# A change to a kernel

A Trainium2 kernel in raw Bass. Each change is traced through the code before it is run; then its result is given, and at the end why.

## The kernel

This version passes the check below. Parts that the changes do not touch are left out, as marked.

~~~python
from contextlib import ExitStack
import concourse.bass as bass
from concourse import mybir
F32 = mybir.dt.float32
F32R = mybir.dt.float32r
U32 = mybir.dt.uint32
ALU = mybir.AluOpType
ACT = mybir.ActivationFunctionType
AX_X = mybir.AxisListType.X
P = 128
class Group:
    def __init__(self, q, r):
        self.q, self.r, self.g = q, r, 4 * r + q
        self.first = isinstance(r, int) and r == 0
    def known(self):
        return isinstance(self.r, int)
    def at_least(self, n):
        return not self.known() or self.g >= n
    def before(self, n):
        return not self.known() or self.g < n
class Chunk:
    def __init__(self, n, j, ex):
        self.n, self.j, self.ex = n, j, ex
        self.tiles = 1 if isinstance(n, int) and n == 0 else ex.FE // P
# ... lines 25 to 31 left out
    def before(self, t):
        if t:
            return self, t - 1
        if isinstance(self.n, int) and self.n == 0:
            return None
        return Chunk(self.n - 1, 1 - self.j, self.ex), self.ex.NT - 1
    def piece(self, tile, i):
        return tile[:, i, 0:self.ex.KC * self.width] if i < 2 else tile[:, i, 0:self.tiles * self.ex.D]
class Experts:
    TERMS = ((0, 0), (1, 0), (0, 1))
    def __init__(self, sem, yn_t, ws, we, w_raw, w_split, g_ps, u_ps):
        self.NE, self.D, self.FE = we[0].shape
        self.FS = ws[0].shape[1]
        self.KC = self.D // P
        self.SPAN = 512
        self.NT = yn_t.shape[3] // self.SPAN
        self.HALF = self.FS % self.FE
        self.yn_t, self.ws, self.we = yn_t, ws, we
        self.w_raw, self.w_split, self.g_ps, self.u_ps = w_raw, w_split, g_ps, u_ps
        self.w_loaded = [sem(f"w_loaded{i}") for i in range(2)]
        self.w_hi_done = sem("w_hi_done")
        self.w_lo_done = sem("w_lo_done")
        self.g_done, self.u_done = sem("g_done"), sem("u_done")
    def load_weights(self, sp, c, kind, at):
        if kind == "shared":
            cols = bass.ds(at, c.width)
            gate, up, down = self.ws[0][:, cols], self.ws[1][:, cols], self.ws[2][cols, :]
        else:
            gate, up, down = (w[at] for w in self.we)
        if not (isinstance(c.n, int) and c.n < 2):
            sp.wait_ge(self.w_lo_done, 3 * c.n - 3)
        for i, src in enumerate((gate, up)):
            sp.dma_start(c.piece(self.w_raw[c.j], i).rearrange("p (k f) -> p k f", k=self.KC),
                         src.rearrange("(k p) f -> p k f", p=P)).then_inc(self.w_loaded[c.j], 16)
        sp.dma_start(c.piece(self.w_raw[c.j], 2).rearrange("p (k d) -> p k d", d=self.D),
                     down.rearrange("(k p) d -> p k d", p=P)).then_inc(self.w_loaded[c.j], 16)
    def upper_weights(self, act, c, i):
        act.activation(c.piece(self.w_split[c.j][:, 0], i), c.piece(self.w_raw[c.j], i), ACT.Copy).then_inc(self.w_hi_done, 1)
# ... lines 70 to 73 left out
    def first_products(self, pe, c, t, f, piece):
        i = c.slot(t, f)
        dst, done = ((self.g_ps, self.g_done), (self.u_ps, self.u_done))[piece]
        n = 0
        for k in range(self.KC):
            for a, b in self.TERMS:
                w = c.piece(self.w_split[c.j][:, a], piece).rearrange("p (k f) -> p k f", k=self.KC)
                mm = pe.matmul(dst[i], w[:, k, f * P:(f + 1) * P], self.yn_t[:, b, k, t * self.SPAN:(t + 1) * self.SPAN],
                               start=(n == 0), stop=(n == 3 * self.KC - 1))
                n += 1
        mm.then_inc(done, 1)
def gated_block(nc, x, ctx_in, g_xattn, g_ffn, w_router, w_gate, w_up, w_down, ws_gate, ws_up, ws_down, w_eg, out):
    B, TOK, D = x.shape
    NE, _, FE = w_gate.shape
    FS = ws_gate.shape[1]
    HEADS = 8
    HD = TOK // HEADS
    HG = 4
    GR = HG * HD
    NG = B * HEADS // HG
    KC = D // P
    SCALE = float(HD) ** -0.5
    EPS = 1e-5
    ROWS = 3 * HD
    PAD = 96
    TOP = 4
    NCOL = NE + 1
    assert TOK == P and D == 512 and KC == 4 and HG * 32 == P and NG == 32 and FE == 256 and TOP == KC
    with ExitStack() as whole:
        def sem(name):
            return whole.enter_context(nc.semaphore(name))
        def held(stack, name, shape, dt=F32):
# ... lines 106 to 112 stand in the diff
            early_stacks = [held(place_of_weights, f"stack{i}", [P, HG, D], F32R) for i in range(4)]
        w_raw = held(whole, "w_raw0", [P, 3, KC * FE])
        w_split = held(whole, "w_split0", [P, 2, 3, KC * FE], F32R)
        score_ps = whole.enter_context(nc.psum_tensor("score_ps", [P, 2, 2, D], F32))
        attn = ExitStack()
        whole.enter_context(attn)
        sb = lambda name, shape, dt=F32: held(attn, name, shape, dt)
        ps = lambda name, shape, dt=F32: attn.enter_context(nc.psum_tensor(name, shape, dt))
        q_stack = early_stacks[0::2] + [sb(f"q_stack{i}", [P, HG, D], F32R) for i in (2, 3)]
        k_stack = early_stacks[1::2] + [sb(f"k_stack{i}", [P, HG, D], F32R) for i in (2, 3)]
        probs = sb("probs", [P, 2, HG, D])
        v_rows = [sb(f"v_rows{i}", [GR, D]) for i in range(2)]
        v_t = [sb(f"v_t{i}", [P, KC, HG, 32]) for i in range(2)]
        maxima = [sb(f"maxima{i}", [P, 4 * HG]) for i in range(2)]
        max_hi = sb("max_hi", [4 * HG, P], F32R)
        max_lo = sb("max_lo", [4 * HG, P], F32R)
        o_sb = sb("o_sb", [P, D])
        recip = sb("recip", [P, KC, HG, 1])
        attn_t = sb("attn_t", [P, KC, TOK])
# ... lines 132 to 139 stand in the diff
        mean_var = [sb(f"mean_var{i}", [P, 2]) for i in range(2)]
        var_eps = [sb(f"var_eps{i}", [P, 1]) for i in range(2)]
        rstd = [sb(f"rstd{i}", [P, 1]) for i in range(2)]
        bn2 = sb("bn2", [P, 6])
        mean_var2 = sb("mean_var2", [P, 2])
        var_eps2 = sb("var_eps2", [P, 1])
        rstd2 = sb("rstd2", [P, 1])
        x_in, k_in = ([y_all[:, b * D:(b + 1) * D] for b in (B - n, B - n + 1)] for n in (2, 4))
        place = lambda a, b: yn_t[:, a, :, b * TOK:(b + 1) * TOK]
        q_hi, k_hi = ([place(0, b) for b in (B - n, B - n + 1)] for n in (2, 4))
        q_lo, k_lo = ([place(1, b) for b in (B - n, B - n + 1)] for n in (2, 4))
        neg_one = y_all[0:2, 0:HG * D]
        in_chunks = lambda tile: tile.rearrange("p (k t) -> p k t", k=KC)
        flat = lambda tile: tile[:, :, :].rearrange("p k t -> p (k t)")
        ex = Experts(sem, yn_t, (ws_gate, ws_up, ws_down), (w_gate, w_up, w_down),
                     w_raw=[w_raw], w_split=[w_split],
                     g_ps=[score_ps[:, i, 0, :] for i in range(2)], u_ps=[score_ps[:, i, 1, :] for i in range(2)])
# ... lines 157 to 160 left out
        m_ps = ps("m_ps", [P, D])
        halves = {n: nc.dram_tensor(f"{n}_dram", (B, HEADS, HD, D), F32, kind="Internal").ap()
                  for n in ("q_hi", "q_lo", "k_hi", "k_lo")}
        s_const, s_setup, s_small, s_tanh = sem("s_const"), sem("s_setup"), sem("s_small"), sem("s_tanh")
        x_loaded = [sem(f"x_loaded{i}") for i in range(2)]
        k_loaded = [sem(f"k_loaded{i}") for i in range(2)]
        halves_stored = [sem(f"halves_stored{i}") for i in range(2)]
        bn_done, mv_done, ve_done, rstd_done, xn_done = (sem(n) for n in ("bn_done", "mv_done", "ve_done", "rstd_done", "xn_done"))
        q_hi_done, q_lo_done, k_hi_done, k_lo_done = (sem(n) for n in ("q_hi_done", "q_lo_done", "k_hi_done", "k_lo_done"))
        stack_loaded = [sem(f"stack_loaded{i}") for i in range(4)]
        max_rows = [sem(f"max_rows{i}") for i in range(4)]
        v_loaded = [sem(f"v_loaded{i}") for i in range(2)]
        res_loaded = [sem(f"res_loaded{i}") for i in range(2)]
        y_kept = [sem(f"y_kept{i}") for i in range(2)]
        sa_done = sem("sa_done")
        max_done = sem("max_done")
        vm_done = sem("vm_done")
        mhi_done, mlo_done, vt_done = sem("mhi_done"), sem("mlo_done"), sem("vt_done")
        sb_done = sem("sb_done")
        exp_done = sem("exp_done")
        pv_done = sem("pv_done")
        o_done = sem("o_done")
        ot_done, rc_done, norm_done = sem("ot_done"), sem("rc_done"), sem("norm_done")
# ... lines 184 to 190 stand in the diff
            return 2 * s.r - 1 if s.q == 1 else 2 * s.r
        def has_back(s):
            return s.q % 2 == 0 and s.at_least(2)
        def has_late(s):
            return s.q % 2 == 1 and s.at_least(3)
        def prepared(s):
            return s.q % 2 == 0 and s.before(NG - 4)
        def slots(eng, slot):
            for g in range(3):
                slot(Group(g, 0))
            with eng.Fori(0, 6) as i:
                for q in (3, 4, 5, 6):
                    slot(Group(q % 4, i + q // 4))
            for g in range(27, NG):
# ... lines 205 to 207 left out
        def _(sp):
# ... lines 209 to 214 left out
            def store_halves(b, j):
                for name, tile, done in (("k_hi", k_hi, k_hi_done), ("k_lo", k_lo, k_lo_done),
                                         ("q_hi", q_hi, q_hi_done), ("q_lo", q_lo, q_lo_done)):
                    sp.wait_ge(done, b + 1)
                    sp.dma_start(halves[name][b].rearrange("h e (k t) -> (h e) k t", k=KC),
# ... lines 220 to 222 left out
            def load_stack(i, b, half, stored):
                sp.wait_ge(halves_stored[half_of_pair(i)], stored)
                for stack, names in ((q_stack, ("q_hi", "q_hi", "q_lo")), (k_stack, ("k_hi", "k_lo", "k_hi"))):
                    for n, name in enumerate(names):
                        src = halves[name][b][half * HG:(half + 1) * HG].rearrange("h e d -> e h d")
                        sp.dma_start(stack[i][n * HD:(n + 1) * HD, :, :].bitcast(F32), src).then_inc(stack_loaded[i], 16)
# ... lines 229 to 246 left out
            def keep_y(b, j):
                sp.wait_ge(yn_done, b + 1)
                sp.dma_start(y_all[:, bass.ds(b * D, D)], x_res[j][:, :]).then_inc(y_kept[j], 16)
            def slot(s):
                if s.before(NG - 2):
                    sp.wait_ge(vm_done, s.g + 1)
                    load_values(s.g + 2, s.q % 2, 2 * s.r + s.q // 2 + 1, s.q % 2)
                if s.q % 2 == 0:
                    b, j = 2 * s.r + s.q // 2, s.q // 2
                    if s.at_least(4):
# ... lines 257 to 259 left out
                if s.before(NG - 1):
# ... lines 261 to 263 left out
                if s.q % 2 == 1 and s.before(NG - 5):
                    load_rows(2 * s.r + 3 + s.q // 2, (s.q // 2 + 1) % 2, True)
                if s.before(NG - 4):
                    sp.wait_ge(sb_done, 16 * s.g + 16)
                    load_stack(s.q, 2 * s.r + 2 + s.q // 2, s.q % 2, 64 * s.r + 128)
            slots(sp, slot)
            sp.wait_ge(sb_done, 16 * (NG - 2))
            ex.load_weights(sp, first_chunk, "shared", 0)
            for j in range(2):
                keep_y(B - 2 + j, j)
            for j in range(2):
                sp.wait_ge(y_kept[j], 16 * (B // 2))
        @block.gpsimd
        def _(pool):
# ... lines 278 to 290 stand in the diff
                pool.wait_ge(k_hi_done, b + 1)
                pool.tensor_tensor(k_lo[j], in_chunks(k_in[j]), k_hi[j].bitcast(F32), ALU.subtract).then_inc(k_lo_done, 1)
            def deviation(b, j):
                pool.wait_ge(ve_done, b + 1)
                pool.tensor_tensor(rstd[j][:, :], var_eps[j][:, :], expo[:, :], ALU.pow).then_inc(rstd_done, 1)
            def prepare(b, j, n):
                pool.wait_ge(k_loaded[j], 16 * n + 16)
                pool.wait_ge(halves_stored[j], 64 * n)
                deviation(b, j)
                pool.tensor_copy(k_hi[j], in_chunks(k_in[j])).then_inc(k_hi_done, 1)
                pool.wait_ge(rstd_done, b + 1)
# ... lines 302 to 314 left out
            def split_yn(b):
                at = bass.ds(b * TOK, TOK)
                pool.wait_ge(ynhi_done, b + 1)
                pool.tensor_tensor(yn_t[:, 1, :, at], yn32[:, :, :], yn_t[:, 0, :, at].bitcast(F32),
                                   ALU.subtract).then_inc(ynlo_done, 1)
            def slot(s):
                if prepared(s):
                    prepare(2 * s.r + 2 + s.q // 2, s.q // 2, s.r + 1)
                if has_late(s):
                    reciprocal_deviation(batch_late(s))
                    split_yn(batch_late(s))
            slots(pool, slot)
            for i in range(3):
                ex.lower_weights(pool, first_chunk, i)
            reciprocal_deviation(B - 1)
# ... lines 330 to 336 stand in the diff
                act.dma_start(k_stack[i][ROWS:PAD, :, :].bitcast(F32), zeros).then_inc(s_setup, 16)
                act.dma_start(k_stack[i][PAD:PAD + 2, :, :].bitcast(F32),
                              neg_one.rearrange("p (h d) -> p h d", h=HG)).then_inc(s_setup, 16)
            act.dma_start(w_r[:, :, 0:NE], w_router.rearrange("(k p) e -> p k e", p=P)).then_inc(s_small, 16)
            act.dma_start(w_r[:, :, NE:NCOL], w_eg.rearrange("(k p) e -> p k e", p=P),
                          allow_slow_non_contiguous=True).then_inc(s_small, 16)
            act.dma_start(g_raw[:, 0:1], g_xattn.partition_broadcast(P)).then_inc(s_small, 16)
            act.dma_start(g_raw[:, 1:2], g_ffn.partition_broadcast(P)).then_inc(s_small, 16)
            def upper_queries(b, j):
                act.wait_ge(xn_done, b + 1)
                act.activation(q_hi[j], xn[j][:, :, :], ACT.Copy).then_inc(q_hi_done, 1)
            for j in range(2):
                act.wait_ge(k_loaded[j], 16)
                act.activation(k_hi[j], in_chunks(k_in[j]), ACT.Copy).then_inc(k_hi_done, 1)
                upper_queries(j, j)
            act.wait_ge(s_small, 64)
            act.activation(tanh_g[:, :], g_raw[:, :], ACT.Tanh).then_inc(s_tanh, 1)
            act.wait_ge(s_setup, 16 * 12)
            def copy_out(g):
                act.wait_ge(pv_done, 4 * g + 4)
                act.wait_ge(ot_done, g)
# ... lines 358 to 364 stand in the diff
                for c in range(KC):
                    if c == 2 and has_late(s):
                        copy_yn(batch_late(s))
                    if c == 3 and prepared(s):
                        upper_queries(2 * s.r + 2 + s.q // 2, s.q // 2)
                    for j in range(HG):
                        n = 16 * s.g + HG * c + j
                        act.wait_ge(sb_done, n + 1)
                        if j == 0 and (c >= 2 or s.at_least(1)):
                            act.wait_ge(pv_done, 4 * s.g + c - 1)
                        act.activation(probs[:, c % 2, j, :], sb_ps[:, j % 2, :], ACT.Exp, scale=SCALE).then_inc(exp_done, 1)
                    if c == 0 and s.at_least(1):
# ... lines 377 to 381 left out
            copy_out(NG - 1)
# ... lines 383 to 385 left out
        def _(dve):
            def statistics(j, n):
                dve.wait_ge(x_loaded[j], 16 * n + 16)
                dve.bn_stats(bn[:, j, :], x_in[j]).then_inc(bn_done, 1)
            def first_variance(b, j):
                dve.bn_aggr(mean_var[j][:, :], bn[:, j, :]).then_inc(mv_done, 1)
                dve.wait_ge(mv_done, b + 1)
                dve.tensor_scalar(var_eps[j][:, :], mean_var[j][:, 1:2], EPS, None, ALU.add).then_inc(ve_done, 1)
            for j in range(2):
                statistics(j, 0)
                dve.wait_ge(bn_done, j + 1)
                first_variance(j, j)
                dve.wait_ge(rstd_done, j + 1)
                dve.tensor_scalar(flat(xn[j]), x_in[j], mean_var[j][:, 0:1], rstd[j][:, 0:1],
# ... lines 400 to 406 stand in the diff
                dve.wait_ge(sa_done, n + 1)
                if u == 0 and not (isinstance(g, int) and g < 2):
                    dve.wait_ge(vm_done, g - 1)
                dve.tensor_reduce(maxima[q % 2][:, 2 * u:2 * u + 2], sa_ps[:, u % 2, :, :], AX_X, ALU.max).then_inc(max_done, 1)
            def values_and_maxima(q, g):
                dve.wait_ge(vm_done, g + 1)
                if not (isinstance(g, int) and g == 0):
                    rows = max_rows[(q - 1) % 4]
                    dve.wait_ge(rows, 32 * ((g - 1) // 4 if isinstance(g, int) else rows_of(q, g)) + 32)
                dve.tensor_copy(max_hi[:, :], m_ps[0:4 * HG, 256:384]).then_inc(mhi_done, 1)
                dve.wait_ge(mhi_done, g + 1)
                dve.tensor_tensor(max_lo[:, :], m_ps[0:4 * HG, 256:384], max_hi[:, :].bitcast(F32), ALU.subtract).then_inc(mlo_done, 1)
                if not (isinstance(g, int) and g < 2):
                    dve.wait_ge(pv_done, 4 * g - 4)
                dve.tensor_copy(v_t[q % 2][:, :, :, 0:HD],
                                m_ps[:, 0:KC * GR].rearrange("p (k h e) -> p k h e", k=KC, h=HG)).then_inc(vt_done, 1)
# ... lines 423 to 425 left out
            def normalise(q, g):
                view = m_ps[:, :].rearrange("p (k h e) -> p k h e", k=KC, h=HG)
                dve.wait_ge(ot_done, g + 1)
                dve.reciprocal(recip[:, :, :, :], view[:, :, :, HD:HD + 1]).then_inc(rc_done, 1)
                if q % 2 == 0 and not (isinstance(g, int) and g == 0):
# ... lines 431 to 433 left out
                dve.tensor_tensor(dst, view[:, :, :, 0:HD], recip[:, :, :, :].to_broadcast([P, KC, HG, HD]),
                                  ALU.mult).then_inc(norm_done, 1)
            def batch_of(q, g):
                return g // 2 if isinstance(g, int) else r_of["batch"]
            def residual(b, j):
                dve.wait_ge(back_done, b + 1)
                dve.wait_ge(res_loaded[j], 16 * r_of["pair"] + 16)
                dve.scalar_tensor_tensor(out=x_res[j][:, :], in0=m_ps[:, :], scalar=tanh_g[:, 0:1], in1=x_res[j][:, :],
                                         op0=ALU.mult, op1=ALU.add).then_inc(y_done, 1)
                dve.wait_ge(y_done, b + 1)
                dve.bn_stats(bn2[:, :], x_res[j][:, :]).then_inc(bn2_done, 1)
            def variance(b):
                dve.bn_aggr(mean_var2[:, :], bn2[:, :]).then_inc(mv2_done, 1)
                dve.wait_ge(mv2_done, b + 1)
                dve.tensor_scalar(var_eps2[:, :], mean_var2[:, 1:2], EPS, None, ALU.add).then_inc(ve2_done, 1)
            def normed(b, j):
                dve.wait_ge(rstd2_done, b + 1)
                dve.wait_ge(ynt_done, b)
                dve.tensor_scalar(yn[:, :], x_res[j][:, :], mean_var2[:, 0:1], rstd2[:, 0:1],
                                  ALU.subtract, ALU.mult).then_inc(yn_done, 1)
# ... lines 454 to 463 stand in the diff
                if has_late(s):
                    r_of["pair"] = s.r - 1 if q == 1 else s.r
                    residual(batch_late(s), 1 if q == 1 else 0)
                    dve.wait_ge(bn2_done, batch_late(s) + 1)
                if prepared(s):
                    statistics(q // 2, s.r + 1)
                    dve.wait_ge(bn_done, 2 * s.r + q // 2 + 3)
                if s.before(NG - 1):
                    unit(q1, g + 1, 4)
                if prepared(s):
                    first_variance(2 * s.r + q // 2 + 2, q // 2)
                if has_late(s):
                    variance(batch_late(s))
                if s.before(NG - 1):
                    unit(q1, g + 1, 5)
                if has_late(s):
                    normed(batch_late(s), 1 if q == 1 else 0)
                if s.before(NG - 1):
                    unit(q1, g + 1, 6)
                if s.at_least(1):
                    r_of["batch"] = 2 * s.r + q // 2
                    normalise((q - 1) % 4, g - 1)
                if s.before(NG - 1):
                    unit(q1, g + 1, 7)
                if s.before(NG - 2):
                    unit(q2, g + 2, 0)
                if s.before(NG - 1):
                    r_of["now"] = s.r
                    values_and_maxima(q1, g + 1)
                if s.before(NG - 2):
                    unit(q2, g + 2, 1)
# ... lines 495 to 501 stand in the diff
                unit(0, 0, u)
            unit(1, 1, 0)
            unit(1, 1, 1)
            values_and_maxima(0, 0)
            unit(1, 1, 2)
            unit(1, 1, 3)
            slots(dve, slot)
            normalise(3, NG - 1)
            r_of["pair"] = B // 2 - 1
            residual(B - 1, 1)
            dve.wait_ge(bn2_done, B)
# ... lines 513 to 523 stand in the diff
                if u == 0 and half == 0:
                    pe.wait_ge(stack_loaded[i], 96 * r + 96)
                if half == 0 and not (isinstance(n, int) and n < 2):
                    pe.wait_ge(max_done, n - 1)
                at = (2 * (u % 2) + half) * P
                mm = pe.matmul(sa_ps[:, u % 2, half, :], q_stack[i][0:PAD, u // 2, at:at + P],
                               k_stack[i][0:PAD, u // 2, :], start=True, stop=True)
                if half == 1:
                    mm.then_inc(sa_done, 1)
            def scores_t(s, c, j):
                n = 16 * s.g + HG * c + j
                if c == 0 and j == 0:
                    pe.wait_ge(max_rows[s.q], 32 * s.r + 32)
                if not (isinstance(n, int) and n < 2):
# ... lines 538 to 540 left out
            def by_values(q, g, c):
                if c == 0:
                    pe.wait_ge(vt_done, g + 1)
                    if not (isinstance(g, int) and g == 0):
                        pe.wait_ge(o_done, g)
                pe.wait_ge(exp_done, 16 * g + 4 * c + 4)
                for j in range(HG):
                    mm = pe.matmul(o_ps[32 * j:32 * j + 32, :], v_t[q % 2][:, c, j, :], probs[:, c % 2, j, :],
                                   start=(c == 0), stop=(c == KC - 1))
                mm.then_inc(pv_done, 1)
            def values_and_maxima(q, g):
                pe.wait_ge(v_loaded[q % 2], 16 * half_of(q, g) + 16)
                pe.wait_ge(max_done, 8 * g + 8)
                pe.transpose(m_ps[0:4 * HG, 256:384], maxima[q % 2][:, :], ident[:, :])
                for c in range(KC):
                    mm = pe.transpose(m_ps[:, c * GR:(c + 1) * GR], v_rows[q % 2][:, c * P:(c + 1) * P], ident[0:GR, 0:GR])
                mm.then_inc(vm_done, 1)
            loop = {}
            def half_of(q, g):
                return g // 2 if isinstance(g, int) else loop["pair"]
            def outputs_t(g):
                pe.wait_ge(o_done, g + 1)
                for c in range(KC):
                    mm = pe.transpose(m_ps[:, c * P:(c + 1) * P], o_sb[:, c * P:(c + 1) * P], ident[:, :])
                mm.then_inc(ot_done, 1)
            def back(b):
                pe.wait_ge(norm_done, 2 * b + 2)
                for c in range(KC):
                    mm = pe.transpose(m_ps[:, c * P:(c + 1) * P], attn_t[:, c, :], ident[:, :])
                mm.then_inc(back_done, 1)
            def normed_t(b):
                pe.wait_ge(yn_done, b + 1)
# ... lines 573 to 583 stand in the diff
                for c in range(KC):
                    for j in range(HG):
                        scores_t(s, c, j)
                        u = 2 * c + j // 2 + (4 if c < 2 else -4)
                        if c < 2 and s.before(NG - 1):
                            scores(q1, g + 1, r + (q + 1) // 4, u, j % 2)
# ... lines 590 to 598 stand in the diff
                            outputs_t(g - 1)
                        if c == 2 and j == 1 and s.before(NG - 1):
                            if has_late(s):
                                pe.wait_ge(yn32_done, batch_late(s) + 1)
                            elif s.at_least(1):
                                pe.wait_ge(norm_done, g)
                            else:
                                pe.wait_ge(vt_done, 1)
                            loop["pair"] = pair_of(s)
                            values_and_maxima(q1, g + 1)
                        if c == 3 and j == 1 and has_back(s):
                            pe.wait_ge(vt_done, g + 2)
                            back(batch_back(s))
                    if c > 0:
                        by_values(q, g, c - 1)
                    elif s.at_least(1):
                        by_values((q - 1) % 4, g - 1, KC - 1)
# ... lines 616 to 625 stand in the diff
                for half in range(2):
                    scores(0, 0, 0, u, half)
            for u in range(2):
                for half in range(2):
                    scores(1, 1, 0, u, half)
            values_and_maxima(0, 0)
            for u in range(2, 4):
                for half in range(2):
                    scores(1, 1, 0, u, half)
            slots(pe, slot)
            by_values(3, NG - 1, KC - 1)
            pe.wait_ge(ex.w_lo_done, 1)
# ... lines 638 to 644 stand in the diff
            pe.wait_ge(norm_done, NG)
            back(B - 1)
            for piece in range(2):
# ... lines 648 to 657 stand in the diff
    TOP = 4
    NCOL = NE + 1
    NSH = ex.FS // FE
    NCH = 1 + NSH + NE
    assert HALF == P and NSH == 5 and FE == 2 * P and NT == 4 and TT == 4
    stack = whole.enter_context(ExitStack())
    sb = lambda name, shape, dt=F32: stack.enter_context(nc.sbuf_tensor(name, shape, dt))
    ps = lambda name, shape, dt=F32: stack.enter_context(nc.psum_tensor(name, shape, dt))
    ex.w_raw.append(sb("w_raw1", [P, 3, KC * FE]))
    ex.w_split.append(sb("w_split1", [P, 2, 3, KC * FE], F32R))
    w_raw, w_split, g_ps, u_ps = ex.w_raw, ex.w_split, ex.g_ps, ex.u_ps
    h_split = [sb(f"h_split{i}", [P, 2, 2, SPAN], F32R) for i in range(2)]
    th = [sb(f"th{i}", [P, SPAN]) for i in range(2)]
# ... lines 671 to 676 stand in the diff
    less = sb("less", [P, B, TOP])
    e_top = sb("e_top", [P, B, TOP])
    e_sum = sb("e_sum", [P, B, 1])
    e_rec = sb("e_rec", [P, B, 1])
    w_top = sb("w_top", [P, B, TOP])
    ids = sb("ids", [P, NE, B])
    hit = sb("hit", [P, NE, B])
    term = sb("term", [P, NE, B])
    scale = sb("scale", [P, NCOL, B])
    th_gate = sb("th_gate", [P, B])
    d_ps = [ps(f"d_ps{i}", [P, D]) for i in range(4)]
    w_loaded, w_hi_done, w_lo_done, g_done, u_done = ex.w_loaded, ex.w_hi_done, ex.w_lo_done, ex.g_done, ex.u_done
    s_ids, s_route, s_routed, s_etop, s_thg = sem("s_ids"), sem("s_route"), sem("s_routed"), sem("s_etop"), sem("s_thg")
# ... lines 690 to 695 stand in the diff
        one(Chunk(1, 1, ex), "shared", HALF)
        with eng.Fori(0, (NSH - 1) // 2) as i:
            for j in range(2):
                one(Chunk(2 * i + 2 + j, j, ex), "shared", (2 * i + 1 + j) * FE + HALF)
        with eng.Fori(0, NE // 2) as i:
            for j in range(2):
                one(Chunk(2 * i + 1 + NSH + j, j, ex), "expert", 2 * i + j)
    def chunks_ahead(eng, one):
        one(Chunk(0, 0, ex), (Chunk(1, 1, ex), 0))
        one(Chunk(1, 1, ex), (Chunk(2, 0, ex), 1))
        with eng.Fori(0, (NCH - 4) // 2) as i:
# ... lines 707 to 710 left out
    block = whole.enter_context(nc.Block())
    @block.sync
    def _(sp):
        def load(c, kind, at):
            if not (isinstance(c.n, int) and c.n == 0):
# ... lines 716 to 718 left out
        for t in range(NT - 1):
            sp.wait_ge(acc_done, 4 * (4 * (NCH - 1) + t) + 4)
            sp.dma_start(rows[:, t * TT:(t + 1) * TT, :],
                         y_all[:, t * TT * D:(t + 1) * TT * D].rearrange("p (b d) -> p b d", b=TT)).then_inc(out_stored, 16)
        for b in range(B - TT, B):
            sp.wait_ge(acc_done, 16 * (NCH - 1) + b + 1)
            sp.dma_start(out[b], y_all[:, b * D:(b + 1) * D]).then_inc(out_stored, 16)
        sp.wait_ge(out_stored, 16 * (NT - 1 + TT))
    @block.gpsimd
    def _(pool):
        pool.iota(ids[:, :, :], pattern=[[1, NE], [0, B]], base=0, channel_multiplier=0,
                  allow_small_or_imprecise_dtypes=True).then_inc(s_ids, 1)
        def hidden(c, following):
            for t in range(NT):
                for f in range(c.tiles):
                    pool.wait_ge(h_hi_done, c.tile(t, f) + 1)
                    pool.tensor_tensor(h_split[t % 2][:, 1, f, :], hid[c.slot(t, f)][:, :],
                                       h_split[t % 2][:, 0, f, :].bitcast(F32), ALU.subtract).then_inc(h_lo_done, 1)
                if t < 3 and following:
                    ex.lower_weights(pool, following[0], t)
# ... lines 739 to 745 stand in the diff
                if not (isinstance(c.n, int) and c.n < 2):
                    act.wait_ge(d_done, 16 * c.n - 16)
            ex.upper_weights(act, c, i)
        def hidden(c, following):
            for t in range(NT):
                for f in range(c.tiles):
                    y, i = c.tile(t, f), c.slot(t, f)
                    act.wait_ge(g_done, y + 1)
                    if not (isinstance(y, int) and y < 2):
                        act.wait_ge(gated_done, y - 1)
                    act.activation(th[i][:, :], g_ps[i], ACT.Tanh, scale=0.5).then_inc(th_done, 1)
                    act.wait_ge(hid_done, y + 1)
                    x = c.unit(t)
                    if not (isinstance(x, int) and x < 2):
                        act.wait_ge(d_done, 4 * x - 4)
# ... lines 761 to 766 stand in the diff
        chunks_ahead(act, hidden)
    @block.vector
    def _(dve):
        n_steps = [0]
        def step(ins):
# ... lines 772 to 777 stand in the diff
            step(dve.tensor_scalar(scale[:, NE, :], th_gate[:, :], tanh_g[:, 1:2], None, ALU.mult))
        def largest():
            for b in range(B):
                dve.max(top_v[:, b, :], logits[:, b, 0:NE]).then_inc(s_routed, 1)
            n_steps[0] += B
            dve.wait_ge(s_routed, n_steps[0])
            dve.tensor_tensor(less[:, :, :], top_v[:, :, 0:TOP], top_v[:, :, 0:1].to_broadcast([P, B, TOP]),
                              ALU.subtract).then_inc(s_route, 1)
        def places():
            for b in range(B):
                dve.max_index(top_i[:, b, :], top_v[:, b, :], logits[:, b, 0:NE]).then_inc(s_routed, 1)
# ... lines 789 to 791 left out
        def weights():
# ... lines 793 to 795 left out
            step(dve.tensor_scalar(e_rec[:, :, :], e_rec[:, :, :], tanh_g[:, 1:2], None, ALU.mult))
            step(dve.tensor_tensor(w_top[:, :, :], e_top[:, :, :], e_rec[:, :, :].to_broadcast([P, B, TOP]), ALU.mult))
            dve.wait_ge(s_ids, 1)
        def spread(ks):
            for k in ks:
                across = lambda t: t[:, :, k:k + 1].rearrange("p b o -> p o b").to_broadcast([P, NE, B])
                step(dve.tensor_tensor(hit[:, :, :], ids[:, :, :], across(top_f), ALU.is_equal))
                if k == 0:
                    step(dve.tensor_tensor(scale[:, 0:NE, :], hit[:, :, :], across(w_top), ALU.mult))
                else:
                    step(dve.tensor_tensor(term[:, :, :], hit[:, :, :], across(w_top), ALU.mult))
                    step(dve.tensor_tensor(scale[:, 0:NE, :], scale[:, 0:NE, :], term[:, :, :], ALU.add))
        def routing(n, t):
# ... lines 809 to 811 left out
            elif part == 3:
                places()
            elif part == 4:
                weights()
            elif part in (5, 6):
                spread((2 * part - 10, 2 * part - 9))
        def accumulate(c, t):
            x = c.unit(t)
            for i in range(TT):
                dve.wait_ge(d_done, 4 * x + i + 1)
                if i == 0 and t == 0:
                    dve.wait_ge(col_done, c.n + 1)
                if not (isinstance(x, int) and x < 4):
                    dve.wait_ge(acc_done, 4 * x + i - 15)
                y_b = y_all[:, (t * TT + i) * D:(t * TT + i + 1) * D]
                dve.scalar_tensor_tensor(out=y_b, in0=d_ps[i][:, :], scalar=col[c.j][:, t * TT + i:t * TT + i + 1],
                                         in1=y_b, op0=ALU.mult, op1=ALU.add).then_inc(acc_done, 1)
        def hidden(c, kind, at):
            src = scale[:, NE, :] if kind == "shared" else scale[:, bass.ds(at, 1), :].rearrange("p o b -> p (o b)")
            for t in range(NT):
                for f in range(c.tiles):
                    y, i = c.tile(t, f), c.slot(t, f)
                    dve.wait_ge(th_done, y + 1)
                    dve.scalar_tensor_tensor(out=gated[i][:, :], in0=th[i][:, :], scalar=1.0, in1=g_ps[i],
                                             op0=ALU.add, op1=ALU.mult).then_inc(gated_done, 1)
                    dve.wait_ge(gated_done, y + 1)
                    dve.wait_ge(u_done, y + 1)
                    if not (isinstance(y, int) and y < 2):
# ... lines 840 to 849 stand in the diff
                    routing(c.n, t)
        chunks(dve, hidden)
        accumulate(Chunk(NCH - 1, 1, ex), NT - 1)
    @block.tensor
    def _(pe):
        def first_products(c, t, f):
            y = c.tile(t, f)
            if t == 0 and f == 0:
# ... lines 858 to 871 stand in the diff
                for f in range(c.tiles):
                    for a, b in ex.TERMS:
                        w = c.piece(w_split[c.j][:, b], 2).rearrange("p (k d) -> p k d", d=D)
                        mm = pe.matmul(d_ps[i][:, :], h_split[t % 2][:, a, f, i * P:(i + 1) * P], w[:, f, :],
                                       start=(n == 0), stop=(n == 3 * c.tiles - 1))
                        n += 1
                mm.then_inc(d_done, 1)
        def chunk(c, kind, at):
            for t in range(NT):
                for f in range(c.tiles):
                    if not (isinstance(c.n, int) and c.n == 0 and t < 2):
# ... lines 883 to 888 stand in the diff
        'L0_ffn_w_sh_gate', 'L0_ffn_w_sh_up', 'L0_ffn_w_sh_down', 'L0_ffn_w_sh_expert_gate']
def kernel(**inputs):
    import numpy as _np
    import concourse.bacc as _bacc
    from concourse import mybir as _mybir
    from concourse.bass_utils import run_bass_kernel_spmd as _run
    nc = _bacc.Bacc("TRN2", target_bir_lowering=False, num_devices=1)
    arrays, args = {}, []
    for name in _INS:
        a = _np.ascontiguousarray(inputs[name])
        arrays[f"in_{name}_dram"] = a
# ... lines 900 to 905 left out
~~~

## The check

Each version is built for the chip and then run in the instruction-level simulator with its race detector on. The run must end, and the outputs must be finite and agree with the reference within bounds. A version can fail by a data race, a semaphore race, a deadlock, NaN or inf, wrong values, a read of memory that it has not written, or a refusal by the build. The simulator fills memory that was never written with NaN and refuses most reads of bytes that still belong to an earlier tile.

## Change 1, to the kernel above

~~~diff
--- before.py
+++ after.py
@@ -106,7 +106,8 @@
             return stack.enter_context(nc.sbuf_tensor(name, shape, dt))
         y_all = held(whole, "y_all", [P, B * D])
         yn_t = held(whole, "yn_t", [P, 2, KC, B * TOK], F32R)
-        logits = held(whole, "logits", [P, B, NCOL])
+        ident = held(whole, "ident", [P, P])
+        w_r = held(whole, "w_r", [P, KC, 32])
         tanh_g = held(whole, "tanh_g", [P, 2])
         with ExitStack() as place_of_weights:
             xn = [held(place_of_weights, f"xn{i}", [P, KC, TOK]) for i in range(2)]
@@ -132,8 +133,6 @@
         x_res = [sb(f"x_res{i}", [P, D]) for i in range(2)]
         yn = sb("yn", [P, D])
         yn32 = sb("yn32", [P, KC, TOK])
-        w_r = sb("w_r", [P, KC, NCOL])
-        ident = sb("ident", [P, P])
         expo = sb("expo", [P, 1])
         g_raw = sb("g_raw", [P, 2])
         bn = sb("bn", [P, 2, 6])
@@ -184,7 +183,6 @@
         back_done, y_done = sem("back_done"), sem("y_done")
         bn2_done, mv2_done, ve2_done, rstd2_done, yn_done = (sem(n) for n in ("bn2_done", "mv2_done", "ve2_done", "rstd2_done", "yn_done"))
         ynt_done, yn32_done, ynhi_done, ynlo_done = (sem(n) for n in ("ynt_done", "yn32_done", "ynhi_done", "ynlo_done"))
-        router_done, logits_done = sem("router_done"), sem("logits_done")
         def batch_back(s):
             return 2 * s.r - 1 if s.q == 0 else 2 * s.r
         def batch_late(s):
@@ -278,13 +276,14 @@
             pool.memset(ident[:, :], 0.0).then_inc(s_const, 1)
             pool.memset(expo[:, :], -0.5).then_inc(s_const, 1)
             pool.memset(probs[:, 0, :, :], 0.0).then_inc(s_const, 1)
+            pool.memset(w_r[:, :, :], 0.0).then_inc(s_const, 1)
             pool.memset(neg_one, -1.0).then_inc(s_const, 1)
-            pool.wait_ge(s_const, 4)
+            pool.wait_ge(s_const, 5)
             pool.affine_select(out=ident[:, :], in_=ident[:, :], compare_op=ALU.not_equal, fill=1.0,
                                base=0, pattern=[[-1, P]], channel_multiplier=1).then_inc(s_const, 1)
             for j in range(2):
                 pool.memset(v_t[j][:, :, :, :], 0.0).then_inc(s_const, 1)
-            pool.wait_ge(s_const, 7)
+            pool.wait_ge(s_const, 8)
             for j in range(2):
                 pool.memset(v_t[j][:, :, :, HD:HD + 1], 1.0).then_inc(s_const, 1)
             def lower_keys(b, j):
@@ -330,7 +329,7 @@
             split_yn(B - 1)
         @block.scalar
         def _(act):
-            act.wait_ge(s_const, 4)
+            act.wait_ge(s_const, 5)
             for i in range(4):
                 zeros = probs[0:PAD - ROWS, 0, :, :]
                 act.dma_start(q_stack[i][ROWS:PAD, :, :].bitcast(F32), zeros).then_inc(s_setup, 16)
@@ -358,7 +357,7 @@
                 act.activation(o_sb[:, :], o_ps[:, :], ACT.Copy).then_inc(o_done, 1)
             def copy_yn(b):
                 act.wait_ge(ynt_done, b + 1)
-                act.wait_ge(router_done, b)
+                act.wait_ge(ynhi_done, b)
                 act.wait_ge(ynlo_done, b)
                 act.activation(yn32[:, :, :].rearrange("p k t -> p (k t)"), m_ps[:, :], ACT.Copy).then_inc(yn32_done, 1)
             def slot(s):
@@ -400,7 +399,7 @@
                                   ALU.subtract, ALU.mult).then_inc(xn_done, 1)
                 dve.wait_ge(q_hi_done, j + 1)
                 dve.tensor_tensor(q_lo[j], xn[j][:, :, :], q_hi[j].bitcast(F32), ALU.subtract).then_inc(q_lo_done, 1)
-            dve.wait_ge(s_const, 9)
+            dve.wait_ge(s_const, 10)
             dve.wait_ge(s_tanh, 1)
             def unit(q, g, u):
                 n = 8 * g + u
@@ -454,10 +453,6 @@
             def upper_half(b):
                 dve.wait_ge(yn32_done, b + 1)
                 dve.tensor_scalar(yn_t[:, 0, :, bass.ds(b * TOK, TOK)], yn32[:, :, :], 1.0, None, ALU.mult).then_inc(ynhi_done, 1)
-            def keep_logits(b):
-                dve.wait_ge(router_done, b + 1)
-                dve.tensor_copy(logits[:, b, :] if isinstance(b, int) else logits[:, bass.ds(b, 1), :].rearrange("p a n -> p (a n)"),
-                                m_ps[:, 0:NCOL]).then_inc(logits_done, 1)
             def slot(s):
                 q, g = s.q, s.g
                 q1, q2 = (q + 1) % 4, (q + 2) % 4
@@ -495,7 +490,6 @@
                     unit(q2, g + 2, 2)
                 if has_late(s):
                     upper_half(batch_late(s))
-                    keep_logits(batch_late(s))
                 if s.before(NG - 2):
                     unit(q2, g + 2, 3)
             for u in range(8):
@@ -513,11 +507,10 @@
             variance(B - 1)
             normed(B - 1, 1)
             upper_half(B - 1)
-            keep_logits(B - 1)
         @block.tensor
         def _(pe):
             pe.wait_ge(s_small, 64)
-            pe.wait_ge(s_const, 9)
+            pe.wait_ge(s_const, 10)
             pe.wait_ge(s_setup, 16 * 12)
             def scores(i, g, r, u, half):
                 n = 8 * g + u
@@ -573,11 +566,6 @@
                 for c in range(KC):
                     mm = pe.transpose(m_ps[:, c * P:(c + 1) * P], yn[:, c * P:(c + 1) * P], ident[:, :])
                 mm.then_inc(ynt_done, 1)
-            def router(b):
-                pe.wait_ge(yn32_done, b + 1)
-                for c in range(KC):
-                    mm = pe.matmul(m_ps[:, 0:NCOL], yn32[:, c, :], w_r[:, c, :], start=(c == 0), stop=(c == KC - 1))
-                mm.then_inc(router_done, 1)
             def slot(s):
                 q, g, r = s.q, s.g, s.r
                 q1, q2 = (q + 1) % 4, (q + 2) % 4
@@ -590,9 +578,7 @@
                         if c >= 2 and s.before(NG - 2):
                             scores(q2, g + 2, r + (q + 2) // 4, u, j % 2)
                         if c == 1 and j == 1 and s.at_least(1):
-                            if q % 2 == 0 and s.at_least(4):
-                                pe.wait_ge(logits_done, 2 * r - 1 + q // 2)
-                            elif q % 2 == 1 and s.at_least(3):
+                            if q % 2 == 1 and s.at_least(3):
                                 pe.wait_ge(y_done, 2 * r + q // 2)
                             else:
                                 pe.wait_ge(vt_done, g + 1)
@@ -616,10 +602,6 @@
                     if c == 1 and has_late(s):
                         pe.wait_ge(norm_done, g)
                         normed_t(batch_late(s))
-                    if c == 2 and has_late(s):
-                        if s.before(NG - 1):
-                            pe.wait_ge(vt_done, g + 2)
-                        router(batch_late(s))
             def pair_of(s):
                 return 2 * s.r + (s.q + 1) // 2
             for u in range(8):
@@ -638,7 +620,7 @@
             pe.wait_ge(ynlo_done, 8)
             pe.wait_ge(max_done, 8 * NG)
             ex.first_products(pe, first_chunk, 0, 0, 0)
-            pe.wait_ge(logits_done, B - 1)
+            pe.wait_ge(yn32_done, B - 1)
             outputs_t(NG - 1)
             pe.wait_ge(ex.w_lo_done, 2)
             ex.first_products(pe, first_chunk, 0, 0, 1)
@@ -648,10 +630,9 @@
                 ex.first_products(pe, first_chunk, 1, 0, piece)
             pe.wait_ge(y_done, B)
             normed_t(B - 1)
-            router(B - 1)
         attn.close()
-        experts(nc, whole, sem, ex, y_all, logits, tanh_g, out)
-def experts(nc, whole, sem, ex, y_all, logits, tanh_g, out):
+        experts(nc, whole, sem, ex, y_all, ident, w_r, tanh_g, out)
+def experts(nc, whole, sem, ex, y_all, ident, w_r, tanh_g, out):
     B, TOK, D = out.shape
     NE, FE, KC, SPAN, NT, HALF = ex.NE, ex.FE, ex.KC, ex.SPAN, ex.NT, ex.HALF
     TT = SPAN // TOK
@@ -671,6 +652,8 @@
     gated = [sb(f"gated{i}", [P, SPAN]) for i in range(2)]
     hid = [sb(f"hid{i}", [P, SPAN]) for i in range(2)]
     col = [sb(f"col{i}", [P, B]) for i in range(2)]
+    logits_t = sb("logits_t", [P, SPAN])
+    logits = sb("logits", [P, B, NCOL])
     top_v = sb("top_v", [P, B, 8])
     top_i = sb("top_i", [P, B, 8], U32)
     top_f = sb("top_f", [P, B, TOP])
@@ -690,6 +673,7 @@
     th_done, gated_done, hid_done, h_hi_done, h_lo_done = (sem(n) for n in ("th_done", "gated_done", "hid_done", "h_hi_done", "h_lo_done"))
     d_done, acc_done = sem("d_done"), sem("acc_done")
     col_done = sem("col_done")
+    router_done, logits_t_done, turned, logits_done = sem("router_done"), sem("logits_t_done"), sem("turned"), sem("logits_done")
     out_stored = sem("out_stored")
     def chunks(eng, one):
         one(Chunk(0, 0, ex), "shared", 0)
@@ -739,7 +723,6 @@
         chunks_ahead(pool, hidden)
     @block.scalar
     def _(act):
-        act.activation(th_gate[:, :], logits[:, :, NE], ACT.Tanh, scale=0.5).then_inc(s_thg, 1)
         def upper_half(c, half, i):
             if i == 0:
                 act.wait_ge(w_loaded[c.j], 48 * half + 48)
@@ -761,6 +744,12 @@
                     act.activation(h_split[t % 2][:, 0, f, :], hid[i][:, :], ACT.Copy).then_inc(h_hi_done, 1)
                 if t < 3 and following:
                     upper_half(*following, t)
+                if isinstance(c.n, int) and c.n == 0 and t == 0:
+                    act.wait_ge(router_done, 1)
+                    act.activation(logits_t[:, :], d_ps[3][:, :], ACT.Copy).then_inc(logits_t_done, 1)
+                if isinstance(c.n, int) and c.n == 0 and t == 1:
+                    act.wait_ge(logits_done, 1)
+                    act.activation(th_gate[:, :], logits[:, :, NE], ACT.Tanh, scale=0.5).then_inc(s_thg, 1)
                 if isinstance(c.n, int) and c.n == 0 and t == 3:
                     act.wait_ge(s_route, 1)
                     act.activation(e_top[:, :, :], less[:, :, :], ACT.Exp).then_inc(s_etop, 1)
@@ -772,6 +761,10 @@
             ins.then_inc(s_routed, 1)
             n_steps[0] += 1
             dve.wait_ge(s_routed, n_steps[0])
+        def keep_logits():
+            dve.wait_ge(turned, 1)
+            dve.tensor_copy(logits[:, :, :].rearrange("p (t i) e -> p i t e", t=NT),
+                            g_ps[0].rearrange("p (i t e) -> p i t e", i=TT, t=NT)[:, :, :, 0:NCOL]).then_inc(logits_done, 1)
         def gate():
             dve.wait_ge(s_thg, 1)
             step(dve.tensor_scalar(th_gate[:, :], th_gate[:, :], 0.5, 0.5, ALU.mult, ALU.add))
@@ -840,10 +833,11 @@
                         dve.wait_ge(h_lo_done, y - 1)
                     dve.scalar_tensor_tensor(out=hid[i][:, :], in0=gated[i][:, :], scalar=0.5, in1=u_ps[i],
                                              op0=ALU.mult, op1=ALU.mult).then_inc(hid_done, 1)
+                if isinstance(c.n, int) and c.n == 0 and t == 0:
+                    keep_logits()
+                    gate()
                 if c.before(t):
                     accumulate(*c.before(t))
-                if isinstance(c.n, int) and c.n == 0 and t == 0:
-                    gate()
                 if t == 0:
                     dve.tensor_copy(col[c.j][:, :], src).then_inc(col_done, 1)
                 if isinstance(c.n, int):
@@ -858,14 +852,31 @@
                 pe.wait_ge(w_lo_done, 3 * c.n + 2)
             if not (isinstance(y, int) and y < 2):
                 pe.wait_ge(hid_done, y - 1)
+            if isinstance(y, int) and y == 2:
+                pe.wait_ge(logits_done, 1)
             for piece in range(2):
                 ex.first_products(pe, c, t, f, piece)
+        def router():
+            for n, (a, k) in enumerate((a, k) for a in range(2) for k in range(KC)):
+                for t in range(NT):
+                    mm = pe.matmul(d_ps[3][32 * t:32 * t + 32, :], w_r[:, k, :],
+                                   ex.yn_t[:, a, k, t * SPAN:(t + 1) * SPAN].bitcast(F32), start=(n == 0), stop=(n == 2 * KC - 1))
+            mm.then_inc(router_done, 1)
+        def turn_logits():
+            pe.wait_ge(logits_t_done, 1)
+            pe.wait_ge(gated_done, 1)
+            pe.wait_ge(hid_done, 1)
+            for i in range(TT):
+                mm = pe.transpose(g_ps[0][:, i * P:(i + 1) * P], logits_t[:, i * P:(i + 1) * P], ident[:, :])
+            mm.then_inc(turned, 1)
         def down(c, t):
             x = c.unit(t)
             if t == 0:
                 pe.wait_ge(w_lo_done, 3 * c.n + 3)
             pe.wait_ge(h_lo_done, c.tile(t, c.tiles - 1) + 1)
             for i in range(TT):
+                if isinstance(x, int) and x == 0 and i == 2:
+                    turn_logits()
                 if not (isinstance(x, int) and x < 1):
                     pe.wait_ge(acc_done, 4 * x + i - 3)
                 n = 0
@@ -883,6 +894,7 @@
                         first_products(c, t, f)
                 if c.before(t):
                     down(*c.before(t))
+        router()
         chunks(pe, chunk)
         down(Chunk(NCH - 1, 1, ex), NT - 1)
 _INS = ['x', 'ctx_2048', 'g_xattn', 'g_ffn', 'L0_ffn_w_router', 'L0_ffn_w_gate', 'L0_ffn_w_up', 'L0_ffn_w_down',
~~~

### Trace

**Step 1. The diff, hunk by hunk.**
- `logits` leaves the whole-kernel buffers. `ident` and `w_r`, now `[P, KC, 32]`, enter them and leave the attention set.
- `router_done` and `logits_done` leave the first part.
- Pool: a memset of `w_r` is added, and the `s_const` thresholds go 4→5, 7→8 and 9→10 on Pool, Act, DVE and PE.
- Act `copy_yn`: `router_done >= b` becomes `ynhi_done >= b`.
- DVE: `keep_logits` per batch is removed, with its calls.
- PE: per-batch `router` is removed, with its `vt_done` wait. The `logits_done` wait before `outputs_t` goes, and the tail waits `yn32_done >= B - 1`.
- `experts` takes `ident, w_r`, and allocates `logits_t` and `logits` plus `router_done, logits_t_done, turned, logits_done`.
- Act: the opening `th_gate` tanh moves to chunk 0, t=1. A copy of `d_ps[3]` to `logits_t` is added at t=0.
- DVE: `keep_logits(); gate()` now run at chunk 0, t=0, before `accumulate`.
- PE: `router()` before `chunks`, `turn_logits()` inside `down` at x=0, i=2, and a `logits_done` wait at y=2.

**Step 2. Constants.** The first five Pool increments are `ident`, `expo`, `probs`, `w_r` and `neg_one`. `affine_select` makes 6, two `v_t` memsets make 8, and two columns of ones make 10. Does Act's DMA into `w_r` follow its memset? `act.wait_ge(s_const, 5)` precedes it, and Pool issues nothing past the fifth increment until `pool.wait_ge(s_const, 5)`, so the five are exactly those. Ordered.

**Step 3. `m_ps` without the router.** For an even slot g, `outputs_t(g-1)` now waits `vt_done, g + 1`. In slot g-1, `values_and_maxima` for g waited `yn32_done` (late case), so `normed_t`'s content had been copied out, and `vt_done` g+1 says that the values written over it have been read. In the last slot, g=31, there is no such overwrite. Batch 14 is copied there and `pe.wait_ge(yn32_done, B - 1)` = 15 covers it.

**Step 4. `yn32` reuse.** Its readers are now DVE `upper_half` and Pool `split_yn`. `copy_yn(b)` waits `ynhi_done >= b` and `ynlo_done >= b`, one for each reader. The PE reader no longer exists.

**Step 5. Space in the second part, per partition.** `y_all` 32768, `yn_t` 65536, two weight sets 2×36864 = 73728, `h_split` 16384, `th`/`gated`/`hid` 12288, `col` 128, `ident` 512, `w_r` 512, `logits_t` 2048: 203904. Top-4 buffers: 512+512+4×256+2×64 = 2176, giving 206080. `ids`, `hit`, `term`, `scale`, `logits`, `th_gate`, `tanh_g`: 320·NE + 200. NE is not printed. With 16 the sum is 211400 against about 208 KiB usable, as the Trainium skill's SBUF page gives it, so it would fit with about 1,400 to spare. The same size also satisfies `NCOL <= 32`.

**Step 6. Router operands.** `w_r[:, k, :]` is 128×32 fp32. The moving operand is 128×512 fp32 through the bitcast. The output is one bank at partitions 32t, a legal column tile. Do the four t groups clear each other's bits with `start=(n == 0)`? The Trainium skill's PSUM page makes the zero region bank × quadrant, and each t owns one quadrant, so they are independent. All 128 rows of `d_ps[3]` are written because `w_r` is zero-padded.

**Step 7. Layout.** `g_ps[0][p, i*128 + 32t + e]` is the logit of batch 4t+i. `"p (t i) e -> p i t e"` matches it.

**Step 8. Bank reuse.** `d_ps[3]` is next written at x=0, i=3, after `turn_logits` waited `logits_t_done, 1`. `g_ps[0]` is read by Act's tanh (before `th_done` 1) and by DVE for `gated`; PE waits `gated_done, 1` and `hid_done, 1` before transposing into it. Its next product is y=2, held by `logits_done, 1`. No conflict on these banks.

**Step 9. Does the chain of waits in chunk 0 advance?** Chunk 0 has one tile, so y = t.
- DVE, t=0: `th_done` 1, `gated_done` 1, `hid_done` 1, then `keep_logits()` waits `turned, 1`.
- Act, t=0: tanh, `hid_done, 1`, `h_hi_done` 1, `upper_half` for chunk 1, then `router_done, 1` and `logits_t_done` 1.
- Pool: `h_lo_done` 1.
- PE: after the router, t=0 and t=1 skip the products. `down(c, 0)` does i=0 and 1, then transposes at i=2, so `turned` is 1.
- DVE: `logits_done` 1. Next is `gate()`, whose first line is `dve.wait_ge(s_thg, 1)`.

**Step 10. Who raises `s_thg`, and when?** Only Act, under `c.n == 0 and t == 1`, and this block stands after the `for f` loop of t=1. In that loop Act does `act.wait_ge(g_done, 2)`, the tanh for y=1, then `act.wait_ge(hid_done, y + 1)`, which is `hid_done >= 2`.

The only increment of `hid_done` is DVE's product into `hid`, one per tile. It stands at 1. The second comes from DVE's t=1 pass, but DVE is still in t=0, in `gate()`, waiting for `s_thg >= 1`. Act waits for DVE's t=1, and DVE waits for an Act instruction that lies behind that wait.

**Step 11. Can anything break the cycle?** Could `hid_done` reach 2 another way? It is created in `experts`, and no other printed line raises it. Could y at t=1 be 0? `Chunk.tile` is not printed, but `y == 2` as the first product of t=2 and `hid_done, y + 1` at t=0 fix the numbering at 0, 1, 2. Could Act pass its queue out of order? The Trainium skill's PSUM page calls the ScalarE queue strict FIFO, so the later tanh cannot overtake the wait. In the old code the `th_gate` tanh opened Act's program, so `gate()` had no such dependency.

**Step 12. Forecast.** Constants, PSUM reuse, layout and operands close on printed lines, and space closes for a plausible NE. The cycle between `hid_done >= 2` on Act and `s_thg >= 1` on DVE is certain on every schedule. PE then stops at t=2 on `acc_done` or h waits, since DVE accumulates nothing. The run is expected to stop there without writing any output.

Verdict before the run: it deadlocks (chance of passing: 3 in 100).

### Result

The version deadlocked.

~~~text
DeadlockException: Deadlock detected!
simulate(): machine quiescent with 24 timeline(s) still parked — deadlock:
  core 0 I-3647: parked on SemWait { wait: SyncWait { sync_type: semaphore, id: 171, ant_name: Some("h_hi_done"), wait_mode: sem_ge_imm, wait_value: Some(2), wait_reg: None }, receive_overhead_ns: 35 }
  core 0 I-3868: parked on SemWait { wait: SyncWait { sync_type: semaphore, id: 170, ant_name: Some("hid_done"), wait_mode: sem_ge_imm, wait_value: Some(2), wait_reg: None }, receive_overhead_ns: 8 }
[cut]
~~~

## Trying a fix

Step 10 found it. The message's `hid_done` wait for 2 is Act's at y=1, ahead of the `s_thg` increment that DVE's `gate()` needs; the `h_hi_done` wait for 2 matches Pool, downstream. The rest is cut. The `th_gate` tanh must precede Act's t=1 loop.

~~~diff
--- before.py
+++ after.py
@@ -748,5 +748,4 @@
                     act.wait_ge(router_done, 1)
                     act.activation(logits_t[:, :], d_ps[3][:, :], ACT.Copy).then_inc(logits_t_done, 1)
-                if isinstance(c.n, int) and c.n == 0 and t == 1:
                     act.wait_ge(logits_done, 1)
                     act.activation(th_gate[:, :], logits[:, :, NE], ACT.Tanh, scale=0.5).then_inc(s_thg, 1)
~~~

Act now waits for `logits_done` at t=0, after `h_hi_done` and `logits_t_done` have reached 1. PE's `down` can therefore reach `turned`, DVE raises `logits_done`, and the tanh releases `gate()` before either engine enters t=1. No count or space changes. What remains are faults that the deadlock hid: router values close to a top-4 tie, or how the four column tiles in `d_ps[3]` accumulate. Chance of passing: 86 in 100.

The patched version passed the check.

The run confirms that the cycle is gone and that it hid no second fault that the check finds; the patched version was not run on a chip. It cures the fault and keeps the batched router. It gives up Act's freedom to start y=1 before `logits_done`. That the tanh "must precede Act's t=1 loop" is too strict: with `gate()` and the `col` copy moved behind DVE's t=1 product into `hid`, ahead of `accumulate`, the tanh could have stayed where it was (by the printed waits; not run).

## Why change 1 failed

An engine's queue runs in order, so an increment placed behind a wait cannot help to meet that wait. Here DVE's second `hid_done` increment lies behind `gate()`, and Act's only `s_thg` increment lay behind the wait for that second one. Before the change, Act's program opened with the `th_gate` tanh.

A chip would hang too (not run): the page that step 11 rests on makes the VectorE queue strict FIFO as well as the ScalarE one.

The trace in hindsight. The forecast before the run was right, and by the real cause: step 10 decided it, and step 11 closed the ways out. Recounted: Pool's constants reach 5, 8 and 10; the per-partition sum is 203904 + 2176 + 320·NE + 200 bytes, which is 211400 for NE = 16. Step 5 rested on that assumed NE; the simulator ran the program, so the build found room. Step 11 inferred `Chunk.tile`, which is left out, and the message's wait value agrees with it. Step 12 left PE's stop as a choice; in `down` the `h_lo_done` wait comes before `acc_done`. The patched version's pass bears out the check's side of steps 2 to 9: constants, `m_ps` and bank reuse, operands and layout.

To carry over. When a producer is moved later in an engine's program, list the waits now ahead of it on that engine, and check that none of them needs, directly or through other engines, anything that stands behind a wait for that producer.
